# A change to a kernel

A Trainium2 kernel in Tile for eight cores. Each change is traced through the code before it is run; then its result is given, and at the end why.

## The inputs

From the reference program:

~~~python
kernel_name = 'mk_vit_tower_cls_d1_tok_img1024_r4_2eb281'
~~~

The reference program's inputs, by name, type and shape, before any split over the cores:

~~~text
x: bfloat16 [16, 3, 256, 256]
cls_tok: bfloat16 [1, 1, 256]
L0_attn_in_proj_w: bfloat16 [768, 256]
L0_attn_in_proj_b: bfloat16 [768]
L0_attn_out_w: bfloat16 [256, 256]
L0_attn_out_b: bfloat16 [256]
L0_ffn_w1: bfloat16 [1024, 256]
L0_ffn_conv_w: bfloat16 [1024, 1, 3]
L0_ffn_conv_b: bfloat16 [1024]
L0_ffn_w2: bfloat16 [256, 1024]
~~~

## The kernel

This version passes the check below. Parts that the changes do not touch are left out, as marked.

~~~python
import math
from concourse import mybir
DT = mybir.dt
F32, F32R, F16, BF16, I16 = DT.float32, DT.float32r, DT.float16, DT.bfloat16, DT.int16
A = mybir.AluOpType
AF = mybir.ActivationFunctionType
# ... lines 7 to 14 stand in the diff
    nc = tc.nc
    V, S, G, T = nc.vector, nc.scalar, nc.gpsimd, nc.tensor
    out = outs[0]
    with (
        tc.sbuf_pool(name="const", bufs=1) as cp,
        tc.sbuf_pool(name="work", bufs=1) as wp,
        tc.psum_pool(name="psum", bufs=1) as pp,
    ):
        S.preload_act_table_set("natural_log_exp_and_others")
        xt = {}
        for im in range(2):
            for par in range(2):
                t = cp.tile([128, 3, 258], BF16, name=f"x{im}{par}")
                V.memset(t[:, :, 0:1], 0.0)
                V.memset(t[:, :, 257:258], 0.0)
                src = ins["x"][im].rearrange("c (p two) w -> two p c w", two=2)[par]
                (nc.sync if par == 0 else nc.scalar).dma_start(out=t[:, :, 1:257], in_=src)
                xt[im, par] = t
        def ctile(shape, dt, name):
            return cp.tile(shape, dt, name=name)
        jk = ctile([128, 128], F32, "jk")
        G.iota(jk[:], pattern=[[1, 128]], base=0, channel_multiplier=-1, allow_small_or_imprecise_dtypes=True)
        eqm, eq0, eqp = ctile([128, 128], F32, "eqm"), ctile([128, 128], F32, "eq0"), ctile([128, 128], F32, "eqp")
# ... lines 38 to 40 left out
        id16, idb = ctile([128, 128], F16, "id16"), ctile([128, 128], BF16, "idb")
        V.tensor_copy(id16[:], eq0[:])
        V.tensor_copy(idb[:], eq0[:])
        sw = {}
        for nm, base in (("su", eqp), ("s0", eq0), ("sd", eqm)):
            for wgt in {"su": (1, -1, 2), "s0": (1, -1, 2, -2), "sd": (1, -1, -2)}[nm]:
                t = ctile([128, 128], BF16, f"{nm}{wgt}".replace("-", "n"))
                V.tensor_scalar(t[:], base[:], float(wgt), None, A.mult)
                sw[nm, wgt] = t
        di, d16 = {}, {}
        for key, wgt in ((2048, 2048.0), (-1, -1.0), (1, 1.0), (-13, -(2.0 ** -13))):
            di[key] = ctile([128, 128], F32, f"di{key}".replace("-", "n"))
            V.tensor_scalar(di[key][:], eq0[:], wgt, None, A.mult)
        for wgt in (8192, -8192):
            d16[wgt] = ctile([128, 128], F16, f"dh{wgt}".replace("-", "n"))
            V.tensor_scalar(d16[wgt][:], eq0[:], float(wgt), None, A.mult)
        def cbias(val, name):
            t = ctile([128, 1], F32, name)
            V.memset(t[:], float(val))
            return t
        b_r11 = cbias(11 * LN2, "b_r11")
        b_yh = cbias(22 * LN2, "b_yh")
        b_half = cbias(-LN2, "b_half")
        b_eps = cbias(1e-5, "b_eps")
        b_m1536 = cbias(-1536.0, "b_m1536")
# ... lines 66 to 146 stand in the diff
            l, y, yh = sm("sq_l", n), sm("sq_y", n), sm("sq_yh", n)
            S.activation(out=l[:], in_=v, func=AF.Ln)
            S.activation(out=y[:], in_=l[:], func=AF.Exp, scale=-0.5)
            S.activation(out=yh[:], in_=l[:], func=AF.Exp, scale=-0.5, bias=b_half[:])
            s0 = sm("sq_s0", n, F32R)
            V.tensor_tensor(s0[:], v, y[:], A.mult)
            s0f = s0[:].bitcast(F32)
            d, c, s1, e, r1, r2 = (sm("sq_" + k, n) for k in ("d", "c", "s1", "e", "r1", "r2"))
            V.tensor_tensor(c[:], s0f, s0f, A.mult)
            V.tensor_tensor(d[:], v, c[:], A.subtract)
            V.tensor_tensor(c[:], d[:], yh[:], A.mult)
            V.tensor_tensor(s1[:], s0f, c[:], A.add)
            V.tensor_tensor(e[:], s1[:], s0f, A.subtract)
            V.scalar_tensor_tensor(r1[:], s0f, -2.0, e[:], A.mult, A.mult)
            V.tensor_tensor(r1[:], r1[:], d[:], A.add)
            V.tensor_tensor(r2[:], e[:], e[:], A.mult)
            V.tensor_tensor(r1[:], r1[:], r2[:], A.subtract)
            V.tensor_scalar(c[:], s1[:], 1.0 - 2.0 ** -24, None, A.mult)
            V.tensor_tensor(c[:], s1[:], c[:], A.subtract)
            V.tensor_tensor(d[:], s1[:], c[:], A.mult)
            V.tensor_tensor(e[:], r1[:], d[:], A.is_gt)
            V.scalar_tensor_tensor(d[:], d[:], -1.0, r1[:], A.mult, A.is_ge)
            V.tensor_tensor(e[:], e[:], d[:], A.subtract)
            V.tensor_tensor(e[:], e[:], c[:], A.mult)
            res = dst if dst is not None else sm("sq_res", n)[:]
# ... lines 172 to 178 stand in the diff
            return pair4(c, n)
        def pair4(c, n):
            e = wt("pr2", [128, n, 2])
            v = c[:].rearrange("p t (a two) -> p t a two", two=2)
            V.tensor_tensor(e[:].unsqueeze(3), v[:, :, :, 0:1], v[:, :, :, 1:2], A.add)
            r = wt("pr1", [128, n], bufs=4)
# ... lines 185 to 191 stand in the diff
            for j in range(2):
                V.tensor_tensor(c1[:, :, j, :], v[:, :, j, 0, :], v[:, :, j, 1, :], A.add)
            c2 = wt("s16c", [128, n, 4])
            V.tensor_tensor(c2[:], c1[:, :, 0, :], c1[:, :, 1, :], A.add)
            s = pair4(c2, n)
            mean = sm("ln_m", n)
            V.tensor_scalar(mean[:], s[:], 1.0 / 256.0, None, A.mult)
            d, dd = wt("ln_d", [128, n, 256], bufs=1), wt("ln_dd", [128, n, 256], bufs=1)
            for g in range(n):
                V.tensor_scalar(d[:, g, :], h[:, g, :], mean[:, g:g + 1], None, A.subtract)
            S.activation(out=dd[:], in_=d[:], func=AF.Square)
            vs = sum_b32(dd, n)
            ve = sm("ln_ve", n)
            V.tensor_scalar(ve[:], vs[:], 1.0 / 256.0, 1e-5, A.mult, A.add)
            s = sqrt_rn(ve[:], n)
            r, nsl = sm("ln_r", n), sm("ln_nsl", n)
            V.reciprocal(r[:], s[:])
            sh = sm("ln_sh", n, F32R)
            V.tensor_copy(sh[:], s[:])
# ... lines 211 to 219 stand in the diff
                V.tensor_tensor(ql[:], q0[:], qhf, A.subtract)
                V.scalar_tensor_tensor(rr[:], qhf, nsh[:, g:g + 1], d[:, g, :], A.mult, A.add)
                V.scalar_tensor_tensor(rr[:], qhf, nsl[:, g:g + 1], rr[:], A.mult, A.add)
                V.scalar_tensor_tensor(rr[:], ql[:], nsh[:, g:g + 1], rr[:], A.mult, A.add)
                V.scalar_tensor_tensor(rr[:], ql[:], nsl[:, g:g + 1], rr[:], A.mult, A.add)
                V.scalar_tensor_tensor(ln[:, g, :], rr[:], r[:, g:g + 1], q0[:], A.mult, A.add)
            return ln
        def energy(ln, dst, n=2):
            sq = wt("ln_dd", [128, n, 256], bufs=1)
            S.activation(out=sq[:], in_=ln[:], func=AF.Square)
            sqrt_rn(sum_b32(sq, n)[:], n, dst)
        def attention(h, ln):
# ... lines 232 to 241 stand in the diff
            V.tensor_copy(erow[:, 256:257], en[:, 2:3])
            gt, eq, rank = sm("rk_gt", 3), sm("rk_eq", 3), sm("rk", 3)
            for g in range(3):
                scr = wt("rk_scr", [128, 257])
                V.tensor_scalar(scr[:], erow[:], en[:, g:g + 1], None, A.is_gt, A.add, accum_out=gt[:, g:g + 1])
                V.scalar_tensor_tensor(scr[:], erow[:], en[:, g:g + 1], lt[:, g, :], A.is_equal, A.mult, accum_out=eq[:, g:g + 1])
# ... lines 248 to 259 stand in the diff
                for g in range(2):
                    T.matmul(p_[:, g * 128:(g + 1) * 128], l16[:, g, cs], id16[:], start=True, stop=True)
                T.matmul(p_[:, 256:257], l16c[0:1, cs], ones_h[0:1, 0:1], start=True, stop=True)
                S.activation(out=xT[:, ch, :], in_=p_[:, 0:257], func=AF.Copy)
                p_ = ps()
                T.matmul(p_[:, 0:NSEL], l16[:, 0, cs], P[:, 0, :], start=True, stop=False)
# ... lines 266 to 272 stand in the diff
                    T.matmul(p_[:, 0:257], wT[:, ch, 256 + hc * 128:256 + (hc + 1) * 128], xT[:, ch, :], start=ch == 0, stop=ch == 1)
                S.activation(out=kT[:, hc, :], in_=p_[:, 0:257], func=AF.Identity, bias=bq[:, 2 + hc:3 + hc])
# ... lines 275 to 284 stand in the diff
                for ch in range(2):
# ... lines 286 to 292 stand in the diff
                hc, hh = divmod(u, 2)
# ... lines 294 to 300 stand in the diff
            for g in range(3):
                n = 128 if g < 2 else 1
                p_ = ps()
# ... lines 304 to 321 stand in the diff
            T.matmul(p_[0:NSEL, 0:256], ones_b[:, 0:NSEL], ob[:], start=False, stop=True)
            S.activation(out=os_[0:NSEL, :], in_=p_[0:NSEL, 0:256], func=AF.Copy)
            pd = ps()
            T.matmul(pd[:, 0:256], mean_w[:], l16[:, 0, :], start=True, stop=False)
            T.matmul(pd[:, 0:256], mean_w[:], l16[:, 1, :], start=False, stop=False)
# ... lines 327 to 339 stand in the diff
                V.scalar_tensor_tensor(y[:, g, :], df[:], uns[:, g:g + 1], h[:, g, :] if g < 2 else cls_f[:], A.mult, A.add)
                V.tensor_tensor(y[:, g, :], y[:, g, :], p_[:, 0:256], A.add)
            return y
        def quant_scale(amax, n, tag):
            am, i_, sc, iv = (sm(tag + k, n) for k in ("am", "i", "sc", "iv"))
            V.tensor_scalar(am[:], amax, 1e-5, None, A.max)
            V.reciprocal(i_[:], am[:])
            V.tensor_scalar(sc[:], i_[:], 127.0, None, A.mult)
            V.tensor_scalar(iv[:], am[:], 1.0 / 127.0, None, A.mult)
            return sc, iv
        def ffn_in(y):
# ... lines 351 to 353 left out
                V.bn_aggr(mv[:, g, :], st[:, g, :])
            l, rstd = sm("f_l", 3), sm("f_rstd", 3)
            S.activation(out=l[:].unsqueeze(2), in_=mv[:, :, 1:2], func=AF.Ln, bias=b_eps[:])
            S.activation(out=rstd[:], in_=l[:], func=AF.Exp, scale=-0.5)
            z = wt("fz", [128, 3, 256], bufs=1)
            for g in range(3):
                V.tensor_scalar(z[:, g, :], y[:, g, :], mv[:, g, 0:1], rstd[:, g:g + 1], A.subtract, A.mult)
# ... lines 361 to 372 stand in the diff
                cs = slice(ch * 128, (ch + 1) * 128)
                p_ = ps()
                for g in range(2):
                    T.matmul(p_[:, g * 128:(g + 1) * 128], zq[:, g, cs], id16[:], start=True, stop=True)
                T.matmul(p_[:, 256:257], zq[0:1, 2, cs], ones_h[0:1, 0:1], start=True, stop=True)
                V.tensor_copy(xT2[:, ch, 2:258].rearrange("p (i g) -> p g i", g=2), p_[:, 0:256].rearrange("p (g i) -> p g i", g=2))
# ... lines 379 to 425 stand in the diff
            n = math.prod(shape[1:])
            v = arena[:, used[0]:used[0] + n]
            used[0] += n
            if dt != BF16:
                v = v.bitcast(dt)
            return v if len(shape) == 2 else v.rearrange("p (a b) -> p a b", b=shape[2])
        cls_b = cp.tile([128, 256], BF16, name="cls_b")
        nc.sync.dma_start(out=cls_b[:], in_=ins["cls_tok"][0, 0, :].partition_broadcast(128))
        wip = arena_view([128, 6, 256], BF16)
        nc.sync.dma_start(out=wip, in_=ins["L0_attn_in_proj_w"].rearrange("(t p) e -> p t e", p=128))
        wo = arena_view([128, 2, 256], BF16)
        nc.sync.dma_start(out=wo, in_=ins["L0_attn_out_w"].rearrange("(t p) e -> p t e", p=128))
        w1 = arena_view([128, 8, 256], BF16)
        nc.sync.dma_start(out=w1, in_=ins["L0_ffn_w1"].rearrange("(t p) e -> p t e", p=128))
        w2 = arena_view([128, 2, 1024], BF16)
        nc.sync.dma_start(out=w2, in_=ins["L0_ffn_w2"].rearrange("(t p) e -> p t e", p=128))
        bip = cp.tile([128, 6], BF16, name="bip")
        nc.sync.dma_start(out=bip[:], in_=ins["L0_attn_in_proj_b"].rearrange("(t p) -> p t", p=128))
        ob = cp.tile([1, 256], BF16, name="ob")
# ... lines 445 to 452 stand in the diff
        V.memset(ones_h[:], 1.0)
        ones_b = ctile([1, 128], BF16, "ones_b")
# ... lines 455 to 461 stand in the diff
        V.tensor_scalar(lt[:, 1, 0:128], jk[:], 0.0, None, A.is_le)
        V.tensor_scalar(lt[:, 1, 128:256], jk[:], 0.0, None, A.is_lt)
        V.memset(lt[:, 0:2, 256:257], 1.0)
        iota27 = ctile([128, NSEL], F32, "iota27")
        G.iota(iota27[:], pattern=[[1, NSEL]], base=0, channel_multiplier=0, allow_small_or_imprecise_dtypes=True)
        pm = ctile([128, 8], F32, "pm")
        G.iota(pm[:], pattern=[[-16, 8]], base=0, channel_multiplier=1, allow_small_or_imprecise_dtypes=True)
        bm1, bmask = ctile([128, 8], F32, "bm1"), ctile([128, 8], F32, "bmask")
# ... lines 470 to 472 left out
        cls_f = ctile([128, 256], F32, "cls_f")
        V.tensor_copy(cls_f[:], cls_b[:])
        bq = ctile([128, 6], F32, "bq")
        V.tensor_copy(bq[:], bip[:])
        bq4 = ctile([128, 2], F32, "bq4")
# ... lines 478 to 481 left out
        for ch in range(2):
# ... lines 483 to 487 left out
        woT = ctile([128, 2, 256], F16, "woT")
        for ch in range(2):
            p_ = ps()
            for j in range(2):
                T.matmul(p_[:, j * 128:(j + 1) * 128], wo[:, j, ch * 128:(ch + 1) * 128], idb[:], start=True, stop=True)
            S.activation(out=woT[:, ch, :], in_=p_[:, 0:256], func=AF.Copy)
        def mean_abs(w_ap, name):
            acc = wp.tile([128, 4], F32, name="wq_acc", bufs=2)
            for j in range(4):
                sc = wp.tile([128, 512], F16, name="wq_scr", bufs=2)
                S.activation(out=sc[:], in_=w_ap[:, j * 512:(j + 1) * 512], func=AF.Abs, accum_out=acc[:, j:j + 1])
            p_ = ps()
            for j in range(4):
                T.matmul(p_[:, 0:1], ones_f[:], acc[:, j:j + 1], start=j == 0, stop=j == 3)
            mw = ctile([128, 1], F32, name)
            V.tensor_scalar(mw[:], p_[:, 0:1], 1.0 / 262144.0, 1e-5, A.mult, A.max)
# ... lines 504 to 514 stand in the diff
        ternary(w1q.rearrange("p t e -> p (t e)"), w1.rearrange("p t e -> p (t e)"), iw1)
        ternary(w2q.rearrange("p t e -> p (t e)"), w2.rearrange("p t e -> p (t e)"), iw2)
        w1k = ctile([128, 3, 2, 1024], F16, "w1k")
        for t in range(8):
            dg = wp.tile([128, 3, 128], F16, name="dg", bufs=2)
            V.tensor_tensor(dg[:], eq0[:].unsqueeze(1).broadcast_to([128, 3, 128]), cwf[:, t, :].unsqueeze(2).broadcast_to([128, 3, 128]), A.mult)
            for ch in range(2):
                p_ = ps()
                T.matmul(p_[:, 0:384], w1q[:, t, ch * 128:(ch + 1) * 128], dg[:].rearrange("p k c -> p (k c)"), start=True, stop=True)
                S.activation(out=w1k[:, :, ch, t * 128:(t + 1) * 128], in_=p_[:, 0:384].rearrange("p (k c) -> p k c", k=3), func=AF.Copy)
        w2T = ctile([128, 8, 256], F16, "w2T")
        for c in range(8):
            p_ = ps()
# ... lines 528 to 537 stand in the diff
        S.activation(out=l16c[:], in_=ln_c[:, 0, :], func=AF.Copy)
        def back(im, h):
# ... lines 540 to 556 stand in the diff
~~~

## The check

Each version is built for the chip and then run in the instruction-level simulator with its race detector on. The run must end, and the outputs must be finite and agree with the reference within bounds. A version can fail by a data race, a semaphore race, a deadlock, NaN or inf, wrong values, a read of memory that it has not written, or a refusal by the build. The simulator fills memory that was never written with NaN and refuses most reads of bytes that still belong to an earlier tile. Tile gives a tile its slot at its first write; tiles of one tag take their slots in the order in which the code first writes them, while other ready work may be reordered; a deadlock over slots is found when the kernel is built.

## Change 1, to the kernel above

~~~diff
--- before.py
+++ after.py
@@ -7,8 +7,10 @@
 AX = mybir.AxisListType
 LN2 = math.log(2.0)
 NSEL = 27
-W = 512
-HB = 3
+CW = 256
+HB = 5
+STEP = 3000
+PSB = {"xy": 1, "rho": 2, "E": 2}
 def input_shard_spec():
     return {"x": (("core_a", "core_b", "hbm"), None, None, None)}
 def kernel(tc, ins, outs):
@@ -66,81 +68,173 @@
         def ps(name="big", shape=None, bufs=3):
             return pp.tile(shape or [128, 512], F32, name=name, tag=name, bufs=bufs)
         def wt(name, shape=None, dt=F32, bufs=1):
-            return wp.tile(shape or [128, W], dt, name=name, tag=name, bufs=bufs)
-        def hyp_chunk(im, c):
+            return wp.tile(shape or [128, CW], dt, name=name, tag=name, bufs=bufs)
+        def hyp_ops(im, c, half, hsum):
             xe, xo = xt[im, 0], xt[im, 1]
-            ix, iy = ps("ix", bufs=1), ps("iy", bufs=1)
             R, L, M = slice(2, 258), slice(0, 256), slice(1, 257)
-            for half in range(2):
-                o, o2 = ix[:, half * 256:(half + 1) * 256], iy[:, half * 256:(half + 1) * 256]
-                near, mid = (xo, xe) if half == 0 else (xe, xo)
-                up, dn = ("su", "s0") if half == 0 else ("s0", "sd")
-                taps = ((up, 1, near, R), ("s0", -2, mid, L), (dn, -1, near, L), ("s0", 2, mid, R), (up, -1, near, L), (dn, 1, near, R))
-                for n, (mt, wgt, src, sl) in enumerate(taps):
-                    T.matmul(o, sw[mt, wgt][:], src[:, c, sl], start=n == 0, stop=n == 5)
-                taps = ((dn, -1, L), (dn, -2, M), (up, 1, R), (up, 1, L), (up, 2, M), (dn, -1, R))
-                for n, (mt, wgt, sl) in enumerate(taps):
-                    T.matmul(o2, sw[mt, wgt][:], near[:, c, sl], start=n == 0, stop=n == 5)
-            hb = lambda name, dt=F32, n=HB: wt(name, dt=dt, bufs=n)
-            X, Y, a, al, M1, M2, M3 = (hb("h" + k) for k in ("X", "Y", "a", "al", "M1", "M2", "M3"))
-            ah, Q0, C1 = hb("hah", F32R), hb("hQ0", F16), hb("hC1", I16)
-            ahf = ah[:].bitcast(F32)
-            S.activation(out=X[:], in_=ix[:], func=AF.Abs)
-            S.activation(out=Y[:], in_=iy[:], func=AF.Abs)
-            V.scalar_tensor_tensor(a[:], X[:], 2.0 ** -60, Y[:], A.max, A.max)
-            V.tensor_tensor(X[:], X[:], Y[:], A.min)
-            b = X
-            S.activation(out=Y[:], in_=a[:], func=AF.Ln)
-            S.activation(out=Y[:], in_=Y[:], func=AF.Exp, scale=-1.0, bias=b_r11[:])
-            r11 = Y
-            S.activation(out=ah[:], in_=a[:], func=AF.Copy)
-            G.tensor_tensor(al[:], a[:], ahf, A.subtract)
-            V.tensor_tensor(Q0[:], b[:], r11[:], A.mult)
-            G.tensor_tensor(M1[:], Q0[:], ahf, A.mult)
-            G.tensor_tensor(M2[:], Q0[:], al[:], A.mult)
-            rho = ps("rho", bufs=2)
-            T.matmul(rho[:], di[2048][:], b[:], start=True, stop=False, skip_group_check=True)
-            T.matmul(rho[:], di[-1][:], M1[:], start=False, stop=False, skip_group_check=True)
-            T.matmul(rho[:], di[-1][:], M2[:], start=False, stop=True, skip_group_check=True)
-            V.scalar_tensor_tensor(C1[:], rho[:], 4.0, r11[:], A.mult, A.mult)
-            S.activation(out=M3[:], in_=C1[:], func=AF.Copy)
-            V.tensor_tensor(M1[:], C1[:], ahf, A.mult)
-            G.tensor_tensor(M2[:], C1[:], al[:], A.mult)
-            T.matmul(rho[:], di[-13][:], M1[:], start=False, stop=False, skip_group_check=True)
-            T.matmul(rho[:], di[-13][:], M2[:], start=False, stop=True, skip_group_check=True)
-            V.scalar_tensor_tensor(M1[:], rho[:], 4.0, r11[:], A.mult, A.mult)
-            Ep = ps("E", bufs=1)
-            T.matmul(Ep[:], d16[8192][:], Q0[:], start=True, stop=False)
-            T.matmul(Ep[:], di[1][:], M3[:], start=False, stop=False)
-            T.matmul(Ep[:], di[1][:], M1[:], start=False, stop=False)
-            T.matmul(Ep[:], d16[-8192][:], Q0[:], start=False, stop=True)
-            qq, C, B, t0 = X, Y, M2, al
-            S.activation(out=qq[:], in_=Q0[:], func=AF.Square, scale=2.0 ** -11)
-            S.activation(out=C[:], in_=Ep[:], func=AF.Square, scale=2.0 ** -24)
-            V.scalar_tensor_tensor(B[:], Ep[:], 2.0 ** -34, Q0[:], A.mult, A.mult)
-            V.scalar_tensor_tensor(t0[:], qq[:], 1.0, B[:], A.add, A.add)
-            V.scalar_tensor_tensor(X[:], t0[:], -1.0, qq[:], A.add, A.subtract)
-            G.tensor_tensor(X[:], B[:], X[:], A.subtract)
-            G.tensor_tensor(X[:], X[:], C[:], A.add)
-            V.tensor_tensor(al[:], t0[:], X[:], A.add)
-            t = al
-            S.activation(out=Y[:], in_=t[:], func=AF.Ln)
-            S.activation(out=ah[:], in_=Y[:], func=AF.Exp, scale=0.5)
-            S.activation(out=Y[:], in_=Y[:], func=AF.Exp, scale=-0.5, bias=b_yh[:])
-            s0f, yh, d, e2 = ahf, Y, X, C1
-            S.activation(out=M2[:], in_=s0f, func=AF.Square)
-            V.tensor_tensor(d[:], t[:], M2[:], A.subtract)
-            V.tensor_tensor(e2[:], d[:], yh[:], A.mult)
-            G.tensor_tensor(M1[:], e2[:], s0f, A.mult)
-            S.activation(out=M2[:], in_=e2[:], func=AF.Square, scale=2.0 ** -12)
-            V.scalar_tensor_tensor(M3[:], e2[:], 2.0 ** -23, s0f, A.mult, A.add)
-            V.scalar_tensor_tensor(M1[:], d[:], 2.0 ** 22, M1[:], A.mult, A.subtract)
-            G.tensor_tensor(M1[:], M1[:], M2[:], A.subtract)
-            V.scalar_tensor_tensor(M1[:], M1[:], 2.0 ** -45, yh[:], A.mult, A.mult)
-            V.tensor_tensor(M3[:], M3[:], M1[:], A.add)
-            p = wt("hp", bufs=4)
-            V.tensor_tensor(p[:], a[:], M3[:], A.mult)
-            return p
+            near, mid = (xo, xe) if half == 0 else (xe, xo)
+            up, dn = ("su", "s0") if half == 0 else ("s0", "sd")
+            tx = ((up, 1, near, R), ("s0", -2, mid, L), (dn, -1, near, L), ("s0", 2, mid, R), (up, -1, near, L), (dn, 1, near, R))
+            ty = ((dn, -1, near, L), (dn, -2, near, M), (up, 1, near, R), (up, 1, near, L), (up, 2, near, M), (dn, -1, near, R))
+            tiles, ops = {}, []
+            kinds = {"ah": F32R, "Q0": F16, "C1": I16}
+            def tl(nm):
+                if nm in ("ix", "iy"):
+                    k, j = "xy", nm == "iy"
+                else:
+                    k, j = nm, None
+                if k not in tiles:
+                    if k in PSB:
+                        tiles[k] = ps(k, [128, CW] if j is None else [128, 2, CW], bufs=PSB[k])
+                    elif k == "p":
+                        tiles[k] = wt("hp", bufs=HB)
+                    else:
+                        tiles[k] = wt("h" + k, dt=kinds.get(k, F32), bufs=HB)
+                return tiles[k][:] if j is None else tiles[k][:, int(j), :]
+            def fp(nm):
+                return tl(nm).bitcast(F32) if nm == "ah" else tl(nm)
+            def add(eng, ns, o, ins, fn):
+                ops.append((eng, ns, o, ins, fn))
+            def conv(dst, taps):
+                def go():
+                    for n, (mt, wgt, src, sl) in enumerate(taps):
+                        T.matmul(tl(dst), sw[mt, wgt][:], src[:, c, sl], start=n == 0, stop=n == 5, skip_group_check=True)
+                add("T", 650, dst, (), go)
+            def mm(dst, wgt, src, start=False, stop=False, ns=430):
+                add("T", ns, dst, (src,) if start else (src, dst), lambda: T.matmul(tl(dst), wgt[:], fp(src), start=start, stop=stop, skip_group_check=True))
+            def act(o, i, func, **kw):
+                add("A", 310, o, (i,), lambda: S.activation(out=tl(o), in_=fp(i), func=func, **kw))
+            def tt(o, i, j, op):
+                add("D", 335, o, (i, j), lambda: V.tensor_tensor(tl(o), fp(i), fp(j), op))
+            def gt(o, i, j, op):
+                add("P", 620, o, (i, j), lambda: G.tensor_tensor(tl(o), fp(i), fp(j), op))
+            def stt(o, i, sc, j, op0, op1):
+                add("D", 345, o, (i, j), lambda: V.scalar_tensor_tensor(tl(o), fp(i), sc, fp(j), op0, op1))
+            conv("ix", tx)
+            conv("iy", ty)
+            act("X", "ix", AF.Abs)
+            act("Y", "iy", AF.Abs)
+            stt("a", "X", 2.0 ** -60, "Y", A.max, A.max)
+            tt("X", "X", "Y", A.min)
+            act("Y", "a", AF.Ln)
+            act("Y", "Y", AF.Exp, scale=-1.0, bias=b_r11[:])
+            act("ah", "a", AF.Copy)
+            gt("al", "a", "ah", A.subtract)
+            tt("Q0", "X", "Y", A.mult)
+            gt("M1", "Q0", "ah", A.mult)
+            gt("M2", "Q0", "al", A.mult)
+            mm("rho", di[2048], "X", start=True)
+            mm("rho", di[-1], "M1")
+            mm("rho", di[-1], "M2", stop=True)
+            stt("C1", "rho", 4.0, "Y", A.mult, A.mult)
+            act("M3", "C1", AF.Copy)
+            tt("M1", "C1", "ah", A.mult)
+            gt("M2", "C1", "al", A.mult)
+            mm("rho", di[-13], "M1")
+            mm("rho", di[-13], "M2", stop=True)
+            stt("M1", "rho", 4.0, "Y", A.mult, A.mult)
+            mm("E", d16[8192], "Q0", start=True, ns=107)
+            mm("E", di[1], "M3")
+            mm("E", di[1], "M1")
+            mm("E", d16[-8192], "Q0", stop=True, ns=107)
+            act("X", "Q0", AF.Square, scale=2.0 ** -11)
+            act("Y", "E", AF.Square, scale=2.0 ** -24)
+            stt("M2", "E", 2.0 ** -34, "Q0", A.mult, A.mult)
+            stt("al", "X", 1.0, "M2", A.add, A.add)
+            stt("X", "al", -1.0, "X", A.add, A.subtract)
+            gt("X", "M2", "X", A.subtract)
+            gt("X", "X", "Y", A.add)
+            tt("al", "al", "X", A.add)
+            act("Y", "al", AF.Ln)
+            act("ah", "Y", AF.Exp, scale=0.5)
+            act("Y", "Y", AF.Exp, scale=-0.5, bias=b_yh[:])
+            act("M2", "ah", AF.Square)
+            tt("X", "al", "M2", A.subtract)
+            tt("C1", "X", "Y", A.mult)
+            gt("M1", "C1", "ah", A.mult)
+            act("M2", "C1", AF.Square, scale=2.0 ** -12)
+            stt("M3", "C1", 2.0 ** -23, "ah", A.mult, A.add)
+            stt("M1", "X", 2.0 ** 22, "M1", A.mult, A.subtract)
+            gt("M1", "M1", "M2", A.subtract)
+            stt("M1", "M1", 2.0 ** -45, "Y", A.mult, A.mult)
+            tt("M3", "M3", "M1", A.add)
+            if c == 0:
+                add("D", 335, "sum", ("a", "M3"), lambda: hsum.begin(lambda o: V.tensor_tensor(o, tl("a"), tl("M3"), A.mult)))
+            else:
+                tt("p", "a", "M3", A.mult)
+                add("P", 620, "sum", ("p",), lambda: hsum.add(tl("p")))
+            return ops
+        class ChannelSum:
+            def __init__(self, dst):
+                self.dst, self.acc = dst, None
+            def begin(self, fn):
+                self.acc = wt("hsum", bufs=4)
+                fn(self.acc[:])
+            def add(self, p):
+                last = self.acc is self.dst
+                if not hasattr(self, "n"):
+                    self.n = 0
+                self.n += 1
+                o = self.acc[:] if self.n == 1 else self.dst
+                G.tensor_tensor(o, self.acc[:], p, A.add)
+        def run_chunks(chunks):
+            prog = []
+            ends, free_at = [], {k: [] for k in PSB}
+            for n, ops in enumerate(chunks):
+                wr, rd, base = {}, {}, len(prog)
+                last = {}
+                for e, ns, o, ins, fn in ops:
+                    me, deps = len(prog), set()
+                    for i in ins:
+                        if i in wr:
+                            deps.add(wr[i])
+                    deps.update(rd.get(o, ()))
+                    if o in wr:
+                        deps.add(wr[o])
+                    for k, names in (("xy", ("ix", "iy")), ("rho", ("rho",)), ("E", ("E",))):
+                        if o in names and k not in last and n >= PSB[k]:
+                            deps.update(free_at[k][n - PSB[k]])
+                        if o in names or set(ins) & set(names):
+                            last.setdefault(k, []).append(me)
+                    if not ins and n >= HB:
+                        deps.add(ends[n - HB])
+                    if o == "sum" and n % 3:
+                        deps.add(ends[n - 1])
+                    deps.discard(me)
+                    prog.append((e, ns, deps, fn, n))
+                    wr[o] = me
+                    rd[o] = []
+                    for i in ins:
+                        rd.setdefault(i, []).append(me)
+                ends.append(len(prog) - 1)
+                for k in free_at:
+                    free_at[k].append(last[k])
+            N = len(prog)
+            succ = [[] for _ in range(N)]
+            for i, (_, _, deps, _, _) in enumerate(prog):
+                for d in deps:
+                    succ[d].append(i)
+            tail = [0] * N
+            for i in reversed(range(N)):
+                same = [tail[j] + 150 for j in succ[i] if prog[j][4] == prog[i][4]]
+                tail[i] = prog[i][1] + max(same, default=0)
+            t = dict.fromkeys("DPAT", 0)
+            fin, left = [0] * N, [len(p[2]) for p in prog]
+            ready = {i: 0 for i in range(N) if not left[i]}
+            order = []
+            while ready:
+                i = min(ready, key=lambda i: (max(ready[i], t[prog[i][0]]), prog[i][4] * STEP - tail[i]))
+                e, ns, _, fn, _ = prog[i]
+                fin[i] = t[e] = max(ready.pop(i), t[e]) + ns
+                order.append(i)
+                for j in succ[i]:
+                    left[j] -= 1
+                    if not left[j]:
+                        ready[j] = max(fin[d] + (150 if prog[d][0] != prog[j][0] else 70) for d in prog[j][2])
+            engines = {mybir.EngineType.PE, mybir.EngineType.Activation, mybir.EngineType.DVE, mybir.EngineType.Pool}
+            with tc.manual_schedule(engines=engines):
+                for i in order:
+                    prog[i][3]()
         def sm(name, n, dt=F32):
             return wp.tile([128, n], dt, name=name, tag=name, bufs=2)
         def sqrt_rn(v, n, dst=None):
@@ -172,7 +266,7 @@
             V.tensor_tensor(res, s1[:], e[:], A.add)
             return res
         def sum_b32(z, n=2):
-            b = wt("b32", [128, n, 8])
+            b = wt("b32", [128, n, 8], bufs=2)
             V.tensor_reduce(b[:], z[:].rearrange("p t (b k) -> p t b k", k=32), AX.X, A.add)
             c = wt("b32c", [128, n, 4])
             V.tensor_tensor(c[:], b[:, :, 0:4], b[:, :, 4:8], A.add)
@@ -185,7 +279,7 @@
             V.tensor_tensor(r[:].unsqueeze(2), e[:, :, 0:1], e[:, :, 1:2], A.add)
             return r
         def layernorm_exact(h, n=2):
-            s16 = wt("s16", [128, n, 16])
+            s16 = wt("s16", [128, n, 16], bufs=2)
             V.tensor_reduce(s16[:], h[:].rearrange("p t (g l) -> p t l g", l=16), AX.X, A.add)
             c1 = wt("s16b", [128, n, 2, 4])
             v = s16[:].rearrange("p t (a two b) -> p t a two b", two=2, b=4)
@@ -211,9 +305,9 @@
             nsh = sm("ln_nsh", n)
             V.tensor_scalar(nsh[:], sh[:].bitcast(F32), -1.0, None, A.mult)
             V.scalar_tensor_tensor(nsl[:], s[:], -1.0, sh[:].bitcast(F32), A.mult, A.add)
-            ln = wt("ln", [128, n, 256])
+            ln = wt("ln", [128, n, 256], bufs=2)
             for g in range(n):
-                q0, qh, ql, rr = wt("dv_q0", [128, 256]), wt("dv_qh", [128, 256], F32R), wt("dv_ql", [128, 256]), wt("dv_r", [128, 256])
+                q0, qh, ql, rr = wt("dv_q0", [128, 256], bufs=2), wt("dv_qh", [128, 256], F32R, bufs=2), wt("dv_ql", [128, 256], bufs=2), wt("dv_r", [128, 256], bufs=2)
                 S.activation(out=q0[:], in_=d[:, g, :], func=AF.Copy, scale=r[:, g:g + 1])
                 S.activation(out=qh[:], in_=d[:, g, :], func=AF.Copy, scale=r[:, g:g + 1])
                 qhf = qh[:].bitcast(F32)
@@ -232,10 +326,10 @@
             en = sm("en", 3)
             energy(ln, en[:, 0:2])
             V.tensor_copy(en[:, 2:3], en_c[:])
-            erow = wt("erow", [128, 257])
+            erow = wt("erow", [128, 257], bufs=2)
             p_ = ps()
             for g in range(2):
-                dg = wt("edg", [128, 128])
+                dg = wt("edg", [128, 128], bufs=2)
                 V.tensor_scalar(dg[:], eq0[:], en[:, g:g + 1], None, A.mult)
                 T.matmul(p_[:, g * 128:(g + 1) * 128], ones_f[:], dg[:], start=True, stop=True)
             V.tensor_copy(erow[:, 0:256], p_[:, 0:256])
@@ -248,12 +342,12 @@
             V.tensor_tensor(rank[:], gt[:], eq[:], A.add)
             uns = sm("uns", 3)
             V.tensor_scalar(uns[:], rank[:], float(NSEL) - 0.5, None, A.is_gt)
-            P = wt("P", [128, 3, NSEL], F16)
+            P = wt("P", [128, 3, NSEL], F16, bufs=2)
             for g in range(3):
                 V.tensor_scalar(P[:, g, :], iota27[:], rank[:, g:g + 1], None, A.is_equal)
-            l16 = wt("l16", [128, 2, 256], F16)
+            l16 = wt("l16", [128, 2, 256], F16, bufs=2)
             S.activation(out=l16[:], in_=ln[:], func=AF.Copy)
-            xT, xs = wt("xT", [128, 2, 257], F16), wt("xs", [128, 2, NSEL], F16)
+            xT, xs = wt("xT", [128, 2, 257], F16, bufs=2), wt("xs", [128, 2, NSEL], F16, bufs=2)
             for ch in range(2):
                 cs = slice(ch * 128, (ch + 1) * 128)
                 p_ = ps()
@@ -266,7 +360,7 @@
                 T.matmul(p_[:, 0:NSEL], l16[:, 1, cs], P[:, 1, :], start=False, stop=False)
                 T.matmul(p_[:, 0:NSEL], l16c[0:1, cs], P[0:1, 2, :], start=False, stop=True)
                 V.tensor_copy(xs[:, ch, :], p_[:, 0:NSEL])
-            kT, qbd = wt("kT", [128, 2, 257], F16), wt("qbd", [128, 2, 8, NSEL], F16)
+            kT, qbd = wt("kT", [128, 2, 257], F16, bufs=2), wt("qbd", [128, 2, 8, NSEL], F16, bufs=2)
             for hc in range(2):
                 p_ = ps()
                 for ch in range(2):
@@ -275,10 +369,10 @@
                 p_ = ps()
                 for ch in range(2):
                     T.matmul(p_[:, 0:NSEL], wT[:, ch, hc * 128:(hc + 1) * 128], xs[:, ch, :], start=ch == 0, stop=ch == 1)
-                qt = wt("qt", [128, NSEL])
+                qt = wt("qt", [128, NSEL], bufs=2)
                 S.activation(out=qt[:], in_=p_[:, 0:NSEL], func=AF.Identity, scale=0.25, bias=bq4[:, hc:hc + 1])
                 V.tensor_tensor(qbd[:, hc], qt[:].unsqueeze(1).broadcast_to([128, 8, NSEL]), bmask[:].unsqueeze(2).broadcast_to([128, 8, NSEL]), A.mult)
-            v16 = wt("v16", [128, 3, 256], F16)
+            v16 = wt("v16", [128, 3, 256], F16, bufs=2)
             for g in range(3):
                 n = 128 if g < 2 else 1
                 p_ = ps()
@@ -286,7 +380,7 @@
                     T.matmul(p_[0:n, 0:256], xT[:, ch, g * 128:g * 128 + n], wT[:, ch, 512:768], start=ch == 0, stop=ch == 1)
                 S.activation(out=v16[0:n, g, :], in_=p_[0:n, 0:256], func=AF.Copy)
             at = wt("at", [128, 3, 16 * NSEL], F16)
-            an = wt("an", [128, 4, 257], F16)
+            an = wt("an", [128, 4, 257], F16, bufs=2)
             R4 = 4 * NSEL
             for u in range(4):
                 p_ = ps()
@@ -294,7 +388,7 @@
                 T.matmul(p_[0:R4, 0:257], qbd[:, hc].rearrange("p h q -> p (h q)")[:, hh * R4:(hh + 1) * R4], kT[:, hc, :], start=True, stop=True)
                 nm, sm_, rs = sm("nm", 1), sm("smx", 1), sm("rs", 1)
                 V.tensor_reduce(nm[0:R4, :], p_[0:R4, 0:257], AX.X, A.max, negate=True)
-                ex = wt("ex", [128, 257])
+                ex = wt("ex", [128, 257], bufs=2)
                 S.activation(out=ex[0:R4, :], in_=p_[0:R4, 0:257], func=AF.Exp, bias=nm[0:R4, :], accum_out=sm_[0:R4, :])
                 V.reciprocal(rs[0:R4, :], sm_[0:R4, :])
                 V.tensor_scalar(an[0:R4, u, :], ex[0:R4, :], rs[0:R4, :], None, A.mult)
@@ -304,18 +398,18 @@
                 for u in range(4):
                     T.matmul(p_[0:n, u * R4:(u + 1) * R4], an[0:R4, u, g * 128:g * 128 + n], id16[0:R4, 0:R4], start=True, stop=True)
                 S.activation(out=at[0:n, g, :], in_=p_[0:n, 0:4 * R4], func=AF.Copy)
-            cT = wt("cT", [128, 2, NSEL], F16)
+            cT = wt("cT", [128, 2, NSEL], F16, bufs=2)
             for hc in range(2):
                 p_ = ps()
                 for g in range(3):
                     n = 128 if g < 2 else 1
                     T.matmul(p_[:, 0:8 * NSEL], v16[0:n, g, hc * 128:(hc + 1) * 128], at[0:n, g, hc * 8 * NSEL:(hc + 1) * 8 * NSEL], start=g == 0, stop=g == 2)
-                mk = wt("mk", [128, 8, NSEL])
+                mk = wt("mk", [128, 8, NSEL], bufs=2)
                 V.tensor_tensor(mk[:], p_[:, 0:8 * NSEL].rearrange("p (h q) -> p h q", h=8), bmask[:].unsqueeze(2).broadcast_to([128, 8, NSEL]), A.mult)
-                cr = wt("cr", [128, NSEL])
+                cr = wt("cr", [128, NSEL], bufs=2)
                 V.tensor_reduce(cr[:], mk[:].rearrange("p h q -> p q h"), AX.X, A.add)
                 V.tensor_scalar(cT[:, hc, :], cr[:], bq[:, 4 + hc:5 + hc], None, A.add)
-            os_ = wt("os", [128, 256], F16)
+            os_ = wt("os", [128, 256], F16, bufs=2)
             p_ = ps()
             for hc in range(2):
                 T.matmul(p_[0:NSEL, 0:256], cT[:, hc, :], woT[:, hc, :], start=hc == 0, stop=False)
@@ -327,13 +421,13 @@
             T.matmul(pd[:, 0:256], mean_w[0:1, :], l16c[0:1, :], start=False, stop=True)
             df = wt("df", [128, 256])
             S.activation(out=df[:], in_=pd[:, 0:256], func=AF.Copy, scale=1.0 / 257.0)
-            PT = wt("PT", [128, 3, 128], F16)
+            PT = wt("PT", [128, 3, 128], F16, bufs=2)
             p_ = ps()
             for g in range(2):
                 T.matmul(p_[0:NSEL, g * 128:(g + 1) * 128], P[:, g, :], id16[:], start=True, stop=True)
             T.matmul(p_[0:NSEL, 256:384], P[0:1, 2, :], ones_h[0:1, :], start=True, stop=True)
             V.tensor_copy(PT[0:NSEL].rearrange("p g t -> p (g t)"), p_[0:NSEL, 0:384])
-            y = wt("y", [128, 3, 256])
+            y = wt("y", [128, 3, 256], bufs=2)
             for g in range(3):
                 p_ = ps()
                 T.matmul(p_[:, 0:256], PT[0:NSEL, g, :], os_[0:NSEL, :], start=True, stop=True)
@@ -361,12 +455,12 @@
             am = sm("f_am", 3)
             V.tensor_reduce(am[:], z[:], AX.X, A.max, apply_absolute_value=True)
             sc, iv = quant_scale(am[:], 3, "f1")
-            xT2 = wt("xT2", [128, 2, 260], F16)
+            xT2 = wt("xT2", [128, 2, 260], F16, bufs=2)
             V.memset(xT2[:, :, 0:1], 0.0)
             V.memset(xT2[:, :, 258:259], 0.0)
             zq = wt("zq", [128, 3, 256], F16)
             for g in range(3):
-                z1 = wt("z1", [128, 256], F16)
+                z1 = wt("z1", [128, 256], F16, bufs=2)
                 V.tensor_scalar(z1[:], z[:, g, :], sc[:, g:g + 1], 1536.0, A.mult, A.add)
                 V.tensor_scalar(zq[:, g, :], z1[:], -1536.0, iv[:, g:g + 1], A.add, A.mult)
             for ch in range(2):
@@ -379,47 +473,58 @@
                 V.tensor_copy(xT2[:, ch, 1:2], p_[:, 256:257])
             return xT2
         def ffn_out(im, y, xT2, mine):
+            gl = wt("gl", [128, 8, 257])
+            m = None
+            for c in range(8):
+                p_ = ps()
+                for ch in range(2):
+                    for k in range(3):
+                        T.matmul(p_[:, 0:257], w1k[:, k, ch, c * 128:(c + 1) * 128], xT2[:, ch, k:k + 257], start=ch == 0 and k == 0, stop=ch == 1 and k == 2)
+                S.activation(out=gl[:, c, :], in_=p_[:, 0:257], func=AF.Silu, scale=mw1[:], bias=cbT[:, c:c + 1])
+                ab = wt("gabs", [128, 257], bufs=2)
+                S.activation(out=ab[:], in_=gl[:, c, :], func=AF.Abs)
+                if m is not None:
+                    V.tensor_tensor(ab[:], ab[:], m[:], A.max)
+                m = ab
+            pt = ps()
+            for g in range(2):
+                T.matmul(pt[:, g * 128:(g + 1) * 128], m[:, 1 + g:257:2], eq0[:], start=True, stop=True)
+            T.matmul(pt[0:1, 256:384], m[:, 0:1], eq0[:], start=True, stop=True)
+            am = sm("f2_am", 3)
+            V.memset(am[:], 1.0)
+            V.tensor_reduce(am[:, 0:2], pt[:, 0:256].rearrange("p (g c) -> p g c", g=2), AX.X, A.max)
+            V.tensor_reduce(am[0:1, 2:3], pt[0:1, 256:384], AX.X, A.max)
+            sc, iv = quant_scale(am[:], 3, "f2")
+            pb = ps()
+            for g in range(2):
+                dgs = wt("dgs", [128, 128], bufs=2)
+                V.tensor_scalar(dgs[:], eq0[:], sc[:, g:g + 1], None, A.mult)
+                T.matmul(pb[:, 1 + g:257:2], ones_f[:], dgs[:], start=True, stop=True)
+            T.matmul(pb[:, 0:1], ones_f[0:1, :], sc[0:1, 2:3], start=True, stop=True)
+            V.tensor_scalar(iv[:], iv[:], mw2[:], None, A.mult)
+            gi = wt("gi", [128, 8, 257], I16)
+            gq = gi[:].bitcast(F16)
+            for q in range(4):
+                qs = slice(q * 2, q * 2 + 2)
+                V.tensor_tensor(gi[:, qs, :], gl[:, qs, :], pb[:, 0:257].unsqueeze(1).broadcast_to([128, 2, 257]), A.mult)
+                S.activation(out=gq[:, qs, :], in_=gi[:, qs, :], func=AF.Copy)
             for g in range(3):
                 n = 128 if g < 2 else 1
-                gl = wt("gl", [128, 1024])
-                for nh in range(2):
-                    p_ = ps()
-                    ns = slice(nh * 512, (nh + 1) * 512)
-                    for ch in range(2):
-                        for k in range(3):
-                            c0 = 2 + g + (k - 1) if g < 2 else k
-                            lhs = xT2[:, ch, c0:c0 + 255:2] if g < 2 else xT2[:, ch, c0:c0 + 1]
-                            T.matmul(p_[0:n, :], lhs, w1k[:, k, ch, ns], start=ch == 0 and k == 0, stop=False)
-                    T.matmul(p_[0:n, :], ones_h[0:1, 0:n], cbs[:, ns], start=False, stop=True)
-                    S.activation(out=gl[0:n, ns], in_=p_[0:n, :], func=AF.Silu, scale=mw1[0:n, :])
-                am = sm("f2_am", 1)
-                V.tensor_reduce(am[0:n, :], gl[0:n, :], AX.X, A.max, apply_absolute_value=True)
-                sc, iv = sm("f2_sc", 1), sm("f2_iv", 1)
-                V.tensor_scalar(am[0:n, :], am[0:n, :], 1e-5, None, A.max)
-                V.reciprocal(sc[0:n, :], am[0:n, :])
-                V.tensor_scalar(sc[0:n, :], sc[0:n, :], 127.0, None, A.mult)
-                V.tensor_scalar(iv[0:n, :], am[0:n, :], 1.0 / 127.0, mw2[0:n, :], A.mult, A.mult)
-                gq = wt("gq", [128, 1024], F16)
-                V.tensor_scalar(gq[0:n, :], gl[0:n, :], sc[0:n, :], 1536.0, A.mult, A.add)
-                gT = wt("gT", [128, 8, 128], F16)
-                for q in range(2):
-                    p_ = ps()
-                    for c in range(4):
-                        cc = q * 4 + c
-                        T.matmul(p_[:, c * 128:c * 128 + n], gq[0:n, cc * 128:(cc + 1) * 128], id16[0:n, 0:n], start=True, stop=True)
-                    S.activation(out=gT[:, q * 4:q * 4 + 4, 0:n], in_=p_[:].rearrange("p (c t) -> p c t", c=4)[:, :, 0:n], func=AF.Identity, bias=b_m1536[:])
                 p_ = ps()
                 for c in range(8):
-                    T.matmul(p_[0:n, 0:256], gT[:, c, 0:n], w2T[:, c, :], start=c == 0, stop=c == 7)
-                V.scalar_tensor_tensor(mine[0:n, im, g, :], p_[0:n, 0:256], iv[0:n, :], y[0:n, g, :], A.mult, A.add)
-        def front(im):
-            h = wt("h", [128, 2, 256], bufs=2)
-            pc = [hyp_chunk(im, c) for c in range(3)]
-            s01 = wt("s01")
-            G.tensor_tensor(s01[:], pc[0][:], pc[1][:], A.add)
-            G.tensor_tensor(h[:].rearrange("p g w -> p (g w)"), s01[:], pc[2][:], A.add)
-            return h
-        h0 = front(0)
+                    T.matmul(p_[0:n, 0:256], gq[:, c, 1 + g:257:2] if g < 2 else gq[:, c, 0:1], w2T[:, c, :], start=c == 0, stop=c == 7)
+                V.scalar_tensor_tensor(mine[0:n, g, :], p_[0:n, 0:256], iv[0:n, g:g + 1], y[0:n, g, :], A.mult, A.add)
+        def fronts(ims):
+            hs, chunks = [], []
+            for im in ims:
+                h = wt("h", [128, 2, 256], bufs=2)
+                hs.append(h)
+                for half in range(2):
+                    acc = ChannelSum(h[:, half, :])
+                    chunks += [hyp_ops(im, c, half, acc) for c in range(3)]
+            run_chunks(chunks)
+            return hs
+        h0, h1 = fronts((0, 1))
         arena = cp.tile([128, 8 * 1536], BF16, name="arena", tag="arena")
         used = [0]
         def arena_view(shape, dt):
@@ -445,8 +550,8 @@
         nc.sync.dma_start(out=ob[:], in_=ins["L0_attn_out_b"].rearrange("(o e) -> o e", o=1))
         cw = cp.tile([128, 8, 3], BF16, name="cw")
         nc.sync.dma_start(out=cw[:], in_=ins["L0_ffn_conv_w"].rearrange("(t p) o k -> p t (o k)", p=128))
-        cb = cp.tile([1, 1024], BF16, name="cb")
-        nc.sync.dma_start(out=cb[:], in_=ins["L0_ffn_conv_b"].rearrange("(o e) -> o e", o=1))
+        cb = cp.tile([128, 8], BF16, name="cb")
+        nc.sync.dma_start(out=cb[:], in_=ins["L0_ffn_conv_b"].rearrange("(t p) -> p t", p=128))
         ones_f = ctile([128, 128], F32, "ones_f")
         V.memset(ones_f[:], 1.0)
         ones_h = ctile([128, 128], F16, "ones_h")
@@ -455,7 +560,7 @@
         V.memset(ones_b[:], 1.0)
         mean_w = ctile([128, 128], F16, "mean_w")
         V.memset(mean_w[:], 1.0)
-        lt = ctile([128, 3, 257], F32, "lt")
+        lt = ctile([128, 3, 257], F16, "lt")
         V.memset(lt[:], 0.0)
         V.tensor_scalar(lt[:, 0, 0:128], jk[:], 0.0, None, A.is_lt)
         V.tensor_scalar(lt[:, 0, 128:256], jk[:], 0.0, None, A.is_lt)
@@ -504,11 +609,12 @@
             iw = ctile([128, 1], F32, name + "_i")
             V.reciprocal(iw[:], mw[:])
             return mw, iw
+        tern = arena_view([128, 2048], F16)
         def ternary(dst, src, iw):
-            t1 = wp.tile([128, 2048], F16, name="tern", tag="tern", bufs=1)
-            V.tensor_scalar(t1[:], src, iw[:], 1536.0, A.mult, A.add)
-            V.tensor_scalar(t1[:], t1[:], 1535.0, 1537.0, A.max, A.min)
-            V.tensor_scalar(dst, t1[:], -1536.0, None, A.add)
+            t1 = tern
+            V.tensor_scalar(t1, src, iw[:], 1536.0, A.mult, A.add)
+            V.tensor_scalar(t1, t1, 1535.0, 1537.0, A.max, A.min)
+            V.tensor_scalar(dst, t1, -1536.0, None, A.add)
         mw1, iw1 = mean_abs(w1.rearrange("p t e -> p (t e)"), "mw1")
         mw2, iw2 = mean_abs(w2.rearrange("p t e -> p (t e)"), "mw2")
         w1q, w2q = arena_view([128, 8, 256], F16), arena_view([128, 2, 1024], F16)
@@ -528,10 +634,11 @@
             for j in range(2):
                 T.matmul(p_[:, j * 128:(j + 1) * 128], w2q[:, j, c * 128:(c + 1) * 128], id16[:], start=True, stop=True)
             S.activation(out=w2T[:, c, :], in_=p_[:, 0:256], func=AF.Copy)
-        cbs = ctile([1, 1024], F16, "cbs")
-        V.tensor_scalar(cbs[:], cb[:], iw1[0:1, :], None, A.mult)
-        mine = ctile([128, 2, 3, 256], BF16, "mine")
-        V.memset(mine[:, :, 2, :], 0.0)
+        cbT = ctile([128, 8], F32, "cbT")
+        V.tensor_copy(cbT[:], cb[:])
+        mine = [ctile([128, 3, 256], BF16, f"mine{i}") for i in range(2)]
+        for t in mine:
+            V.memset(t[:, 2, :], 0.0)
         en_c, l16c = ctile([128, 1], F32, "en_c"), ctile([128, 256], F16, "l16c")
         ln_c = layernorm_exact(cls_f[:].unsqueeze(1), 1)
         energy(ln_c, en_c[:], 1)
@@ -540,17 +647,18 @@
             ln = layernorm_exact(h)
             y = attention(h, ln)
             xT2 = ffn_in(y)
-            ffn_out(im, y, xT2, mine)
+            ffn_out(im, y, xT2, mine[im])
         back(0, h0)
-        h1 = front(1)
-        back(1, h1)
-        every = cp.tile([128, 8, 1536], BF16, name="every", tag="arena")
-        with tc.collective(replica_groups=[list(range(8))], shared_outs=[every[:]], sems=1) as cc:
-            (recv,) = cc.sems
-            cc.remote_dma_broadcast_einops(every[:], mine[:].rearrange("p i g w -> p (i g w)"), remote_sem=recv, repeat="R p f -> S p R f")
-            cc.wait_inc(recv, 16, acquire=[every[:]])
-        ev = every[:].rearrange("p r (i g w) -> p r i g w", i=2, g=3)
-        for g in range(2):
-            dst = out.rearrange("b t w -> t b w")[1 + g:257:2] if g == 0 else out.rearrange("b t w -> t b w")[2:257:2]
-            (nc.sync if g == 0 else nc.scalar).dma_start(out=dst.rearrange("p (r i) w -> p r i w", i=2), in_=ev[:, :, :, g, :])
-        nc.sync.dma_start(out=out[:, 0:1, :].rearrange("(r i) t w -> t r i w", i=2), in_=ev[0:1, :, :, 2, :])
+        every = cp.tile([128, 2, 8, 768], BF16, name="every", tag="arena")
+        with tc.collective(replica_groups=[list(range(8))], shared_outs=[every[:]], sems=2) as cc:
+            for im in range(2):
+                if im:
+                    back(1, h1)
+                e = every[:, im]
+                cc.remote_dma_broadcast_einops(e, mine[im][:].rearrange("p g w -> p (g w)"), remote_sem=cc.sems[im], repeat="R p f -> S p R f")
+                cc.wait_inc(cc.sems[im], 16, acquire=[e])
+                ev = e.rearrange("p r (g w) -> p r g w", g=3)
+                dst = out.rearrange("(r i) t w -> i t r w", i=2)[im]
+                for g in range(2):
+                    (nc.sync if g == 0 else nc.scalar).dma_start(out=dst[1 + g:257:2], in_=ev[:, :, g, :])
+                nc.sync.dma_start(out=dst[0:1], in_=ev[0:1, :, 2, :])
~~~

### Trace

1. The hunks in order, without judgement:
 - Constants: `CW = 256`, `HB = 5`, `PSB = {"xy": 1, "rho": 2, "E": 2}`.
 - `hyp_chunk` becomes `hyp_ops` plus `run_chunks`. Half-width chunks are listed as operations, ordered by a simulated clock and emitted under `tc.manual_schedule`. PSUM tag `xy` holds `ix` and `iy`.
 - Work tiles in layernorm, attention and `ffn_in` get `bufs=2`.
 - `ffn_out` is rewritten with channels on partitions (`gl`, `gabs`, `dgs`, `gi`, `pt`, `pb`).
 - `fronts` runs 12 chunks for both images before the weights load.
 - `cb`/`cbT` become [128, 8], `lt` becomes F16, `tern` moves into the arena, and `mine` becomes two tiles.
 - The tail sends each image separately with `sems=2`, and `back(1, h1)` stands inside the collective.

2. PSUM count. `xy` is [128, 2, 256] F32 = 2 KiB, one bank. `rho` takes 2, `E` 2 and `big` 3. The total is 1+2+2+3 = 8 banks, exactly what exists. This closes.

3. Do `ix` and `iy` destroy each other's sums in one bank? Each `conv` emits six matmuls in one `go`, with `start=n == 0`. The Trainium skill (PSUM) says that the first matmul's flag clears bits over the bank, not data. Either group is complete before the other starts, so its data stands.

4. Which edges do the convolutions get? `conv` calls `add("T", 650, dst, (), go)`, so there are no inputs. The edge to the previous owner of the bank is added by `if o in names and k not in last and n >= PSB[k]`. For chunk n, `ix` comes first, finds `xy` absent from `last`, and receives `free_at["xy"][n - 1]`. Directly after, `last.setdefault(k, []).append(me)` puts `xy` into `last`. When `iy` of the same chunk arrives, `k not in last` is false. It has no inputs, no earlier reader and no earlier writer. Its only possible edge is `ends[n - HB]`, for n >= 5. So `iy` of chunks 1 to 4 has zero dependencies, not even on its own `ix`. Question: does the list scheduler hoist such an `iy` ahead of the owner of the single `xy` slot?

5. Start of the clock. The key is (start time, chunk*3000 - tail). At 0 the ready entries are ix0, iy0, iy1, iy2, iy3, iy4.
 - ix0 runs 0-650 on T, then iy0 650-1300. Chunk 1's tail is longer by 150+620 = 770, less than 3000, so chunk 0 wins.
 - X0 starts at 800 on A and ends at 1110.
 - Y0 is ready at 1450; iy1 can start at 1300. iy1 is emitted at 1300-1950 and makes the second `xy` tile.
 - Y0 runs 1450-1760. a0 is ready at 1910 and runs on D 1910-2255.
 - ix1 waits for ix0, iy0, X0, Y0 and is ready at 1910. At T = 1950 it beats iy2 by one STEP and runs 1950-2600.
 So far the hoist is harmless: iy1 waits for X0 and Y0, neither of which needs anything behind iy1 on the PE.

6. The next trip.
 - Y1 is ready at 2100 and runs on A 2100-2410.
 - Ln of chunk 0 is ready at 2255+150 = 2405 and runs 2410-2720.
 - The minimum `X` of chunk 0 runs on D 2325-2660, so the first `rho` matmul is ready at 2810.
 - At T = 2600, ix2 is not ready because X1 has not run. iy2 has no edge and runs 2600-3250. It makes the third `xy` tile.
 - The `ah` copy runs on A 2720-3030.
 - At 3030 Exp of chunk 0 competes with X1. X1's tail exceeds Exp's by 310+150+345+150+335+150+310+150 = 1900, plus 770, about 2670. That is less than 3000, so Exp wins and runs 3030-3340. X1 runs 3340-3650.

7. The deciding trip.
 - At T = 3250 the first `rho` matmul of chunk 0 is ready and wins, 3250-3680.
 - The second `rho` matmul needs M1, which needs Q0 (D, 3490-3825) and then 620 ns on Pool, so it comes much later.
 - ix2 needs X1 and becomes ready at 3650+150 = 3800.
 - iy3 has no edge and can start at 3680. The key puts 3680 before 3800.
 The emitted PE order is therefore ..., iy2, rho0, iy3, ..., ix2.

8. What this asks of the slot. `tl("iy")` in chunk 3 creates a fresh `xy` tile, `tiles[k] = ps(k, ..., bufs=PSB[k])` with one buffer, and iy3 is its first write. The slot is owned by chunk 2's tile, first written by iy2. That tile is not finished: ix2 must still write `tiles["xy"][:, 0, :]`, and X2 and Y2 must read it. Its release depends on all its accessors. So iy3 waits for X2, X2 waits for ix2, and ix2 stands behind iy3 in the PE order.

9. Could ix2 overtake? The emission is inside `with tc.manual_schedule(engines=engines)`, whose list includes PE, and `for i in order: prog[i][3]()` sets that order. The Trainium skill (TensorE) says matmuls start and complete in program order; only weight loads are pulled ahead. ix2 cannot run before iy3. The wait closes on itself: a slot deadlock, found when the kernel is built.

10. The remaining places, briefly.
 - Arena: 1536+512+2048+2048 = 6144, `tern` 2048, `w1q` and `w2q` 4096, total 12288 = 8*1536. It fits exactly.
 - `every` is 2*8*768 = 12288 elements, the same size.
 - `ChannelSum`: the first add writes `acc`, the second writes `dst`, ordered by `if o == "sum" and n % 3`. The values are complete for three channels.
 - `ffn_out`: `m[:, 1 + g:257:2]` has 128 columns for both g. `am` is filled by the memset before `am[0:1, 2:3]`. `pb` columns 0 to 256 are all written before `gi` reads them.
 - `cbT` is copied from `cb`, and `mine` group 2 is cleared for all partitions. These close.
 - Collective: each image has its own semaphore, and the wait for 16 precedes the stores. Nothing printed points to an earlier failure.

11. Weighing. Steps 4 to 9 give a fault set by a deterministic clock, not by run-time timing, and it is met while the kernel is built. Nothing in the other hunks comes before it. The forecast is a deadlock over the single `xy` slot, because `iy` lacks the bank-free edge that only `ix` receives.

Verdict before the run: it deadlocks (chance of passing: 8 in 100).

### Result

The version passed the check.

## Why change 1 passed

A near version was refused by the build:

~~~text
ValueError: Not enough space for pool "work" with 144.53125 kb per partition, max_allocated=0 in MemoryType.SB. There was 139.59375 kb per partition left
Pool allocated at kernel.py:22
~~~

From that version to this one (the hunks that bear on the fault; 3 others are left out):

~~~diff
--- before.py
+++ after.py
@@ -82,13 +82,11 @@
                 if nm in ("ix", "iy"):
                     k, j = "xy", nm == "iy"
-                elif nm in ("rho", "E"):
-                    k, j = "re", nm == "E"
                 else:
                     k, j = nm, None
                 if k not in tiles:
-                    if j is not None:
-                        tiles[k] = ps(k, [128, 2, CW], bufs=PSB[k])
+                    if k in PSB:
+                        tiles[k] = ps(k, [128, CW] if j is None else [128, 2, CW], bufs=PSB[k])
                     elif k == "p":
-                        tiles[k] = wt("hp", bufs=4)
+                        tiles[k] = wt("hp", bufs=HB)
                     else:
                         tiles[k] = wt("h" + k, dt=kinds.get(k, F32), bufs=HB)
@@ -339,5 +337,5 @@
             gt, eq, rank = sm("rk_gt", 3), sm("rk_eq", 3), sm("rk", 3)
             for g in range(3):
-                scr = wt("rk_scr", [128, 257], bufs=2)
+                scr = wt("rk_scr", [128, 257])
                 V.tensor_scalar(scr[:], erow[:], en[:, g:g + 1], None, A.is_gt, A.add, accum_out=gt[:, g:g + 1])
                 V.scalar_tensor_tensor(scr[:], erow[:], en[:, g:g + 1], lt[:, g, :], A.is_equal, A.mult, accum_out=eq[:, g:g + 1])
@@ -422,5 +420,5 @@
             T.matmul(pd[:, 0:256], mean_w[:], l16[:, 1, :], start=False, stop=False)
             T.matmul(pd[:, 0:256], mean_w[0:1, :], l16c[0:1, :], start=False, stop=True)
-            df = wt("df", [128, 256], bufs=2)
+            df = wt("df", [128, 256])
             S.activation(out=df[:], in_=pd[:, 0:256], func=AF.Copy, scale=1.0 / 257.0)
             PT = wt("PT", [128, 3, 128], F16, bufs=2)
@@ -505,5 +503,6 @@
             T.matmul(pb[:, 0:1], ones_f[0:1, :], sc[0:1, 2:3], start=True, stop=True)
             V.tensor_scalar(iv[:], iv[:], mw2[:], None, A.mult)
-            gi, gq = wt("gi", [128, 8, 257], I16), wt("gq", [128, 8, 257], F16)
+            gi = wt("gi", [128, 8, 257], I16)
+            gq = gi[:].bitcast(F16)
             for q in range(4):
                 qs = slice(q * 2, q * 2 + 2)
@@ -562,5 +561,5 @@
         mean_w = ctile([128, 128], F16, "mean_w")
         V.memset(mean_w[:], 1.0)
-        lt = ctile([128, 3, 257], F32, "lt")
+        lt = ctile([128, 3, 257], F16, "lt")
         V.memset(lt[:], 0.0)
         V.tensor_scalar(lt[:, 0, 0:128], jk[:], 0.0, None, A.is_lt)
~~~

The easiest break is the single `xy` slot. In chunks 1 to 4 `iy` has no bank edge: `k not in last` is already false once `ix` is entered. Only the emitted order keeps `ix` of the slot's owner ahead of the next `iy`. The edge that delays the clock is `deps.update(rd.get(o, ()))`: `act("Y", "a", AF.Ln)` overwrites `Y`, which `tt("X", "X", "Y", A.min)` reads.

Recounted: that min ends at 2660, so chunk 0's Ln is ready at 2810. X1 is ready at 2750 and runs 2750-3060, so ix2 is ready at 3210. After the first `rho` matmul (3250-3680), ix2 and iy3 can both start at 3680, and `prog[i][4] * STEP` chooses ix2. Likewise chunk 1's first `rho` matmul runs 4330-4760, chunk 0's first `E` matmul (Q0 ends at 4505, so it is ready at 4655) 4760-4867 and iy3 4867-5517, by when ix3 (ready 5100) beats iy4. From chunk 5, `if not ins and n >= HB` holds `iy` back.

The near version failed on space, short by 144.53125 - 139.59375 = 4.9375 KiB, 5056 bytes. `gq = gi[:].bitcast(F16)` saves 4112 bytes, single-buffered `rk_scr` and `df` 1028 and 1024, the F16 `lt` 1542 in the const pool; `hp` at `HB` costs 1024. The net is 6682 before padding, enough.

On a chip. No chip run of this version is shown, and a pass in the simulator leaves that open.

The trace in hindsight. Step 6 went wrong: "Ln of chunk 0 is ready at 2255+150 = 2405" counts only the input `a`. The dependency of the output `Y` on its reader was not checked, although `rd.setdefault(i, []).append(me)` and `deps.update(rd.get(o, ()))` print it. The same step had the min ending at 2660, so 2660+150 = 2810 was available.

With it, the rivalry of Exp and X1 at 3030 vanishes, and ix2 is ready at 3210 instead of 3800. Step 7's order, iy3 before ix2, therefore falls, and with it the cycle of steps 8 and 9 and the forecast of step 11. Step 4's finding stands: `iy` lacks the bank edge. The slot argument of step 8 is right only for an order that does not arise.

Step 10 named no earlier failure without weighing the work pool, although the change adds many `bufs=2` tiles; that was the near version's actual fault.

To carry over. When a hand-written list scheduler fixes the order in which tiles of a one-slot tag are first written, compute each ready time from every edge it adds, write-after-read included, before claiming that one operation overtakes another. When the same change doubles work tiles, weigh the pool too.
